# A change to a kernel

A Trainium2 kernel in Tile. Each change is traced through the code before it is run; then its result is given, and at the end why.

## The inputs

From the reference program:

~~~python
kernel_name = 'mk_gnn_resnorm_d2_gnn_r32_e14e48'
~~~

The reference program's inputs, by name, type and shape:

~~~text
x: float32 [3125, 64]
src: int32 [100000]
dst: int32 [100000]
edge_attr_3: float32 [100000, 3]
edge_weight1: float32 [100000, 1]
L0_gnn_Wi: float32 [128, 64]
L0_gnn_bi: float32 [128]
L0_gnn_Wq: float32 [4, 128, 128]
L0_gnn_bq: float32 [4, 128]
L0_gnn_Wk: float32 [4, 128, 128]
L0_gnn_bk: float32 [4, 128]
L0_gnn_Wv: float32 [4, 128, 128]
L0_gnn_bv: float32 [4, 128]
L0_gnn_Ws: float32 [4, 128, 128]
L0_gnn_bs: float32 [4, 128]
L0_gnn_Wbeta: float32 [4, 1, 384]
L0_gnn_ln_g: float32 [4, 128]
L0_gnn_ln_b: float32 [4, 128]
L0_gnn_W1: float32 [4, 512, 128]
L0_gnn_b1: float32 [4, 512]
L0_gnn_W2: float32 [4, 128, 512]
L0_gnn_b2: float32 [4, 128]
L0_gnn_Wo: float32 [64, 128]
L0_gnn_bo: float32 [64]
L1_gnn_mw1: float32 [144, 128]
L1_gnn_mb1: float32 [128]
L1_gnn_mw2: float32 [128, 64]
L1_gnn_mb2: float32 [64]
L1_gnn_uw1: float32 [128, 64]
L1_gnn_ub1: float32 [64]
L1_gnn_uw2: float32 [64, 64]
L1_gnn_ub2: float32 [64]
L1_gnn_ln_g: float32 [64]
L1_gnn_ln_b: float32 [64]
~~~

## The kernel

This version passes the check below. Parts that the changes do not touch are left out, as marked.

~~~python
from contextlib import ExitStack
import concourse.bass as bass
import concourse.tile as tile
from concourse import mybir
from concourse.masks import make_identity
from concourse._compat import with_exitstack
F32 = mybir.dt.float32
BF16 = mybir.dt.bfloat16
I32 = mybir.dt.int32
AF = mybir.ActivationFunctionType
ALU = mybir.AluOpType
AX = mybir.AxisListType
ET = mybir.EngineType
PSUM = bass.MemoryType.PSUM
DRAM = bass.MemoryType.DRAM
P = 128
N = 3125
NT = (N + P - 1) // P
NP = NT * P
E = 100000
EP = 125
EC = E // EP
IC = 2
IS = IC * P
NR = (E + IS - 1) // IS
SR = 4
ER = (NR + SR - 1) // SR * SR * IC
NI = NR + NT - 1
GC = 4
GS = GC * P
HEADS = 8
DH = 16
DX = DH + 1
HID = 128
IB = 16
BC = IB * IC
GB = BC // GC
NBAT = (NI + IB - 1) // IB
NIT = NBAT * IB
NCH = NIT * IC
NG = NCH // GC
NC = (NCH + P - 1) // P
NCP = NC * P
DT = 4
SPB = 16
CI = 164
CC = CI * IC
# ... lines 48 to 52 left out
ORDER = [i * IC + c for c in range(IC) for i in range(GC // IC)]
GH = GC // IC * HEADS
LAG = GB + 6
IN_TILE = "tile numbers are clamped to the node tiles when they are computed"
def bcast(ap, dims):
    return bass.AP(tensor=ap.tensor, offset=ap.offset, ap=dims)
class Consts:
    def __init__(self, nc, pool):
        self.ident = pool.tile([P, P], F32, name="ident")
        make_identity(nc, self.ident)
        self.iota = pool.tile([P, P], F32, name="iota")
        nc.gpsimd.iota(self.iota, pattern=[[1, P]], base=0, channel_multiplier=0,
                       allow_small_or_imprecise_dtypes=True)
        self.ones = pool.tile([P, P], F32, name="ones")
        nc.vector.memset(self.ones, 1.0)
        self.part = pool.tile([P, 1], F32, name="part")
        nc.gpsimd.iota(self.part, pattern=[[0, 1]], base=0, channel_multiplier=1,
                       allow_small_or_imprecise_dtypes=True)
def counting_sort(tc, k, dst, dst_c, src_c, w_c, ed_d):
    nc = tc.nc
    with tc.tile_pool(name="sort", bufs=1) as one, tc.tile_pool(name="sortw", bufs=3) as work, \
# ... lines 74 to 102 left out
        for c in range(0, EC, 100):
            nc.vector.tensor_tensor(
                hot_hi[:, c:c + 100, :],
                k.iota[:EP, :NT].unsqueeze(1).to_broadcast([EP, 100, NT]),
                hi_f[:, c:c + 100].unsqueeze(2).to_broadcast([EP, 100, NT]), op=ALU.is_equal)
        def hot_lo(c, n):
            t = work.tile([EP, n, P], BF16, name=f"hot_lo{n}")
            nc.vector.tensor_tensor(
                t, k.iota[:EP, :].unsqueeze(1).to_broadcast([EP, n, P]),
                lo_f[:, c:c + n].unsqueeze(2).to_broadcast([EP, n, P]), op=ALU.is_equal)
# ... lines 113 to 122 left out
        nc.vector.tensor_scalar(upper, k.iota, k.part, None, op0=ALU.is_gt)
# ... lines 124 to 128 left out
        nc.vector.tensor_tensor_scan(tend, tot, tot, 0.0, op0=ALU.add, op1=ALU.bypass)
# ... lines 130 to 134 left out
        before = one.tile([EP, EP], F32, name="before")
        nc.vector.tensor_scalar(before, k.iota[:EP, :EP], k.part[:EP], None, op0=ALU.is_lt)
        run_ps = ps1.tile([P, NT], F32, name="run_ps")
        nc.tensor.matmul(run_ps, k.ident, base, start=True, stop=False, skip_group_check=True)
        run = base
        for c in range(0, EC, GC):
# ... lines 141 to 145 left out
            nc.vector.tensor_scalar(hot_t, lo_row, k.part, None, op0=ALU.is_equal)
            t = hot_lo(c, GC)
            rank = work.tile([EP, 2, GC], F32, name="rank")
            for i in range(GC):
# ... lines 150 to 152 left out
                nc.tensor.matmul(run_ps, t[:, i, :], hot_hi[:, c + i, :], start=False,
                                 stop=False, skip_group_check=True)
                run = work.tile([P, NT], F32, name="run")
                nc.scalar.copy(run, run_ps)
                same = work.tile([EP, EP], F32, name="same")
                nc.vector.scalar_tensor_tensor(
                    same, node_row[:, i * EP:(i + 1) * EP], dst_f[:, c + i:c + i + 1], before,
                    op0=ALU.is_equal, op1=ALU.mult, accum_out=rank[:, 0, i:i + 1])
                at = work.tile([EP, NT], F32, name="at")
                nc.vector.scalar_tensor_tensor(
                    at, at_ps[:EP], 1.0, hot_hi[:, c + i, :],
                    op0=ALU.mult, op1=ALU.mult, accum_out=rank[:, 1, i:i + 1])
            slot = work.tile([EP, GC], I32, name="slot")
            nc.vector.tensor_add(slot, rank[:, 0, :], rank[:, 1, :])
            for i in range(GC):
                st = nc.gpsimd.indirect_dma_start(
                    out=ed_d.rearrange("r (s j) -> (r s) j", j=3),
                    out_offset=bass.IndirectOffsetOnAxis(ap=slot[:, i:i + 1], axis=0),
                    in_=rec[:, c + i, :], in_offset=None)
                tc.declare_no_dep(st.ins, group="scatter", reason="each edge has its own place")
                tc.add_to_no_dep_group("scatter", st.ins)
def order_edges(tc, k, edges, dst, dst_c, src_c, w_c, dram):
    nc = tc.nc
    ed_d = dram.tile([ER, 3 * P], I32, name="ed_d")
    with tc.tile_pool(name="order", bufs=1) as one, \
# ... lines 178 to 183 left out
        nc.vector.tensor_reduce(downs, down, axis=AX.X, op=ALU.add)
# ... lines 185 to 195 left out
def sort_edges(tc, k, ed_d, keep, dram, keep2):
    nc = tc.nc
    tg = keep.tile([1, NCP // IC], I32, name="tg")
    src_i = keep.tile([P, NCP], I32, name="src_i")
    dloc = keep.tile([P, NCP], F32, name="dloc")
    last = keep2.tile([P, 2, NCP - C0], F32, name="last")
    window = keep2.tile([1, NCP - C0], I32, name="window")
    begins_d = dram.tile([NIT, IS + 1], BF16, name="begins_d")
    chain_d = dram.tile([NBAT, 2 * (IB + 1)], BF16, name="chain_d")
    goes_on = keep.tile([1, NBAT], F32, name="goes_on")
# ... lines 206 to 212 left out
    with tc.tile_pool(name="sort2", bufs=1) as one, tc.tile_pool(name="sort2w", bufs=2) as work, \
            tc.tile_pool(name="sort2p", bufs=2, space=PSUM) as ps, \
            tc.tile_pool(name="sort2q", bufs=1, space=PSUM) as ps1:
        H = ER // IC // SR
# ... lines 217 to 219 left out
        step = one.tile([H, SR], F32, name="step")
        nc.vector.tensor_copy(step, first)
        less = one.tile([H, SR], F32, name="less")
        nc.vector.tensor_single_scalar(less, step, float(DT), op=ALU.is_lt)
# ... lines 224 to 226 left out
        nc.vector.tensor_reduce(n_low, less_ps, axis=AX.X, op=ALU.add)
        nc.vector.tensor_scalar(n_low, n_low, -1.0, 0.0, op0=ALU.add, op1=ALU.max)
        nc.vector.tensor_scalar_add(n_low, n_low, float(DT))
        nc.vector.tensor_scalar(step, step, k.part[:H], None, op0=ALU.add)
        diag = one.tile([H, SR, H], F32, name="diag")
        for c in range(SR):
            nc.vector.tensor_scalar(diag[:, c, :], k.ident[:H, :H], step[:, c:c + 1],
                                    float(c * H), op0=ALU.add, op1=ALU.add)
            nc.vector.tensor_mul(diag[:, c, :], diag[:, c, :], k.ident[:H, :H])
# ... lines 236 to 243 left out
        nc.vector.tensor_single_scalar(part_i, chunk, IC - 1, op=ALU.bitwise_and)
        nc.vector.tensor_single_scalar(chunk, chunk, IC.bit_length() - 1,
# ... lines 246 to 250 left out
        nc.vector.tensor_scalar(item, item, n_low, None, op0=ALU.add)
# ... lines 252 to 255 left out
        row = one.tile([P, NC], F32, name="row")
        for c in range(NC):
            upto = work.tile([P, SR * H], F32, name="upto", bufs=1)
            nc.vector.tensor_scalar(upto, steps, item[:, c:c + 1], None, op0=ALU.is_le,
                                    op1=ALU.add, accum_out=row[:, c:c + 1])
        nc.vector.tensor_scalar(row, row, -1.0, 0.0, op0=ALU.add, op1=ALU.max)
# ... lines 262 to 267 left out
        nc.vector.scalar_tensor_tensor(at_row, row, float(IC), part_f, op0=ALU.mult, op1=ALU.add)
        rec = one.tile([P, NC, P, 3], I32, name="rec")
        for c in range(NC):
            nc.gpsimd.indirect_dma_start(
                out=rec[:, c].rearrange("p s j -> p (s j)"), out_offset=None, in_=ed_d[:],
                in_offset=bass.IndirectOffsetOnAxis(ap=at_row[:, c:c + 1], axis=0))
        tdiag = one.tile([P, NC, P], F32, name="tdiag")
        for c in range(NC):
            nc.vector.tensor_scalar(tdiag[:, c, :], k.ident, tile_f[:, c:c + 1], None,
                                    op0=ALU.mult)
        for c in range(0, NC, GC):
# ... lines 279 to 283 left out
            nc.vector.tensor_scalar_min(tg[:, c * P // IC:(c + n) * P // IC],
                                        t_ps[:, :n * P:IC], float(NT - 1))
# ... lines 286 to 289 left out
        nc.vector.tensor_single_scalar(low_tile, tile_f, float(DT), op=ALU.is_lt)
        nc.vector.tensor_scalar_mul(tile_f, tile_f, float(P))
        nc.vector.tensor_sub(sl[:, 1], sl[:, 2], tile_f.unsqueeze(2).to_broadcast([P, NC, P]))
# ... lines 293 to 307 left out
        for c in range(NC):
            t_ps = ps.tile([P, 2, P], F32, name="t_ps")
            for j in range(2):
                nc.tensor.transpose(t_ps[:, j, :], sl[:, j, c, :], k.ident)
# ... lines 312 to 317 left out
        nc.vector.tensor_scalar(local, ins, -1000.0, 1000.0, op0=ALU.mult, op1=ALU.add)
        nc.vector.tensor_add(local, local, sl[:, 1, c0:])
        lo = one.tile([P, m], F32, name="lo")
        nc.vector.tensor_reduce(lo, local, axis=AX.X, op=ALU.min)
        nc.vector.tensor_scalar(lo, lo, float(P - DW), 0.0, op0=ALU.min, op1=ALU.max)
        nc.vector.tensor_sub(local, sl[:, 1, c0:], lo.unsqueeze(2).to_broadcast([P, m, P]))
        nc.vector.tensor_mul(ins, ins, low_tile[:, c0:].unsqueeze(2).to_broadcast([P, m, P]))
# ... lines 325 to 327 left out
        nc.vector.tensor_reduce(bad, wide.rearrange("p c s -> p (c s)"), axis=AX.X, op=ALU.max)
# ... lines 329 to 331 left out
        nc.vector.tensor_single_scalar(off, n_low, float(NIT - SPB * IB), op=ALU.is_lt)
# ... lines 333 to 335 left out
        n_bad = keep.tile([1, 1], I32, name="n_bad")
# ... lines 337 to 341 left out
        nc.vector.scalar_tensor_tensor(place[:, 0], place[:, 1], -float(P), sl[:, 0, c0:],
                                       op0=ALU.mult, op1=ALU.add)
        nc.vector.scalar_tensor_tensor(place[:, 1], place[:, 1], float(DW), local,
                                       op0=ALU.mult, op1=ALU.add)
        nc.vector.scalar_tensor_tensor(place[:, 1], place[:, 1], 1.0, ins,
                                       op0=ALU.add, op1=ALU.mult)
        nc.vector.tensor_scalar_add(place[:, 1], place[:, 1], -1.0)
        for c in range(m):
            t_ps = ps.tile([P, 2, P], F32, name="t_ps")
            for j in range(2):
                nc.tensor.transpose(t_ps[:, j, :], place[:, j, c, :], k.ident)
            nc.vector.tensor_copy(last[:, :, c * P:(c + 1) * P], t_ps)
        nc.vector.tensor_add(lo, lo, tile_f[:, c0:])
        for c in range(m):
            nc.vector.tensor_scalar(tdiag[:, c, :], k.ident, lo[:, c:c + 1], None, op0=ALU.mult)
# ... lines 357 to 359 left out
        nc.vector.tensor_scalar_min(window, w_ps[:, :m * P], float(DT * P - DW))
# ... lines 361 to 373 left out
        chain = one.tile([1, NBAT, 2, IB + 1], BF16, name="chain")
        nc.vector.memset(chain, -BIG)
        for d in range(3):
            col = one.tile([P, nb], F32, name=f"ccol{d}")
            if d < 2:
                nc.vector.tensor_reduce(col, begins[:, :, d:d + IS], axis=AX.X, op=ALU.min)
            else:
                nc.vector.tensor_copy(col, begins[:, :, 0])
            row_ps = ps.tile([1, nb, P], F32, name="crow")
            for b in range(nb):
                nc.tensor.transpose(row_ps[:, b, :], col[:, b:b + 1], k.ident)
            row = row_ps.rearrange("o n p -> o (n p)")[:, :NIT].rearrange(
                "o (n b) -> o n b", b=IB)
            if d == 0:
                nc.vector.tensor_copy(chain[:, :, 0, 1:], row)
            elif d == 1:
                nc.vector.tensor_copy(chain[:, :, 1, :IB - 1], row[:, :, :IB - 1])
            else:
                nc.vector.tensor_single_scalar(goes_on, row[:, :, 0], 0.0, op=ALU.is_equal)
        nc.sync.dma_start(chain_d.rearrange("n c -> (n c)").unsqueeze(0),
                          chain.rearrange("o n d b -> o (n d b)"))
    general = nc.values_load(n_bad[0:1, 0:1], min_val=0, max_val=P * 3)
    return dict(tg=tg, src_i=src_i, dloc=dloc, begins_d=begins_d, chain_d=chain_d,
                goes_on=goes_on, drow_d=drow_d, wrow_d=wrow_d, last=last, window=window,
# ... lines 398 to 405 stand in the diff
        self.into = [keep.tile([1, IB, HEADS], F32, name=f"into{i}") for i in range(2)]
        nc.vector.memset(self.into[1], -BIG)
# ... lines 408 to 414 stand in the diff
        nc.vector.tensor_copy(col, col_ps)
# ... lines 416 to 422 stand in the diff
                              row_ps.rearrange("o (b h) -> o b h", h=HEADS))
    def steps(self, n, alpha, ex):
        nc, work = self.tc.nc, self.work
        rows, after = self.rows[n % 2], self.rows[(n + 1) % 2]
        begins = work.tile([P, IS + 1], BF16, name="begins")
        nc.sync.dma_start(begins, bcast(self.s["begins_d"][n * IB:, :],
                                        [[IS + 1, IB], [0, HEADS], [1, IS + 1]]))
        chain = work.tile([1, 2, HEADS * (IB + 1)], BF16, name="chain")
        for d in range(2):
            nc.sync.dma_start(chain[:, d, :].rearrange("o (h b) -> o h b", h=HEADS),
# ... lines 433 to 449 stand in the diff
        nc.vector.tensor_copy(self.into[0].rearrange("o b h -> o h b"), state[:, :, :IB])
        nc.vector.tensor_copy(after[:, :, 0:1], state[:, :, IB:])
        col = yield from self.column(self.into[0])
        nc.vector.tensor_tensor_scan(fwd, begins[:, :IS], at_f, col, op0=ALU.add, op1=ALU.max)
        top = work.tile([P, IS], F32, name="top", bufs=1)
        def backward(init):
            nc.vector.tensor_tensor_scan(top[:, ::-1], begins[:, 1:][:, ::-1], fwd[:, ::-1], init,
                                         op0=ALU.add, op1=ALU.max)
        backward(-BIG)
        back = work.tile([1, HEADS, IB + 1], F32, name="back")
        nc.vector.memset(back[:, :, IB:], -BIG)
        yield from self.row(top[:, 0:1], back[:, :, :IB])
        flat = back.rearrange("o h b -> o (h b)")[:, ::-1]
        nc.vector.tensor_tensor_scan(flat, chain[:, 1, ::-1], flat, -BIG,
                                     op0=ALU.add, op1=ALU.max)
        nc.vector.tensor_copy(self.into[1][:, :IB - 1, :].rearrange("o b h -> o h b"),
                              back[:, :, 1:IB])
        col = yield from self.column(self.into[1])
        backward(col)
        nc.vector.tensor_sub(at_f, at_f, top)
        if n:
# ... lines 471 to 477 stand in the diff
        yield
        nc.scalar.activation(at_f, at_f, AF.Exp, scale=1.0 / DH ** 0.5)
# ... lines 480 to 496 stand in the diff
            nc.vector.tensor_scalar_add(self.scale, scale_ps, 1.0)
def tile_numbers(nc, tg, g, engines):
    i = g * GC // IC
    _, v = nc.values_load_multi_w_load_instructions(
        tg[0:1, i:i + TB], engines=engines, min_val=0, max_val=NT - 1,
        skip_runtime_bounds_check_because=IN_TILE)
    return v
def item_of(g, c):
    return (g * GC + c) // IC % TB
def node_rows(nc, s, g, work, bufs=2):
    row = work.tile([P, GS], BF16, name="hrow", bufs=bufs)
    nc.sync.dma_start(row, bcast(s["drow_d"][g * GC:, :], [[0, P], [1, GS]]))
    return row
def hot_rows(nc, k, row, work, bufs=2):
    hot = work.tile([P, GS], BF16, name="hrows", bufs=bufs)
    nc.vector.tensor_scalar(hot, row, k.part, None, op0=ALU.is_equal)
    return hot
def hot_cols(nc, k, s, g, work, bufs=2):
    hot = work.tile([P, GC, P], F32, name="hcols", bufs=bufs)
    nc.vector.tensor_tensor(
        hot, k.iota.unsqueeze(1).to_broadcast([P, GC, P]),
        s["dloc"][:, g * GC:(g + 1) * GC].unsqueeze(2).to_broadcast([P, GC, P]), op=ALU.is_equal)
    return hot
def parts(nc, work, x, out):
    rest = x
    for i in range(3):
        nc.scalar.copy(out[:, :, i, :], rest)
        if i < 2:
            left = work.tile([P, GC, HID], F32, name=f"left{i}")
            nc.gpsimd.tensor_sub(left[:, :x.shape[1]], rest, out[:, :, i, :])
            rest = left[:, :x.shape[1]]
def gather(nc, s, table, g, out, order=range(GC)):
    for x, c in enumerate(order):
        i = g * GC + c
        nc.gpsimd.indirect_dma_start(
            out=out[:, x, :], out_offset=None, in_=table[:],
            in_offset=bass.IndirectOffsetOnAxis(ap=s["src_i"][:, i:i + 1], axis=0))
def moments(tc, x, eps, work):
# ... lines 535 to 541 left out
    nc.scalar.activation(rstd, mv[:, :, 1], AF.Sqrt, bias=eps)
# ... lines 543 to 545 left out
    nc = tc.nc
    for t in range(t0, t1):
        nc.vector.tensor_scalar(out[:, t, :], x[:, t, :], mv[:, t, 0:1], rstd[:, t:t + 1],
                                op0=ALU.subtract, op1=ALU.mult)
def over_tiles(row, n):
    return row.unsqueeze(1).to_broadcast([P, n, row.shape[-1]])
def row_tile(nc, pool, row, name, bufs=None):
    n = row.shape[-1]
    t = pool.tile([P, n], F32, name=name, bufs=bufs)
# ... lines 555 to 565 stand in the diff
        if g >= AHEAD:
            gather_rows(nc, s, a, g)
        if kept == "load":
            hots[g] = work.tile([P, GS], BF16, name="hrows", bufs=4)
            nc.sync.dma_start(hots[g], a["hrows_d"][g])
        else:
            rows[g] = node_rows(nc, s, g, work, 3)
    def one_hot(g):
        if kept != "load":
            hots[g] = hot_rows(nc, k, rows.pop(g), work)
        if kept == "store":
            nc.sync.dma_start(a["hrows_d"][g], hots[g])
    def columns(g):
        if kept == "load":
            cols[g] = work.tile([P, GC, P], F32, name="hcols", bufs=4)
            nc.sync.dma_start(cols[g], a["hcols_d"][g])
    def select(g):
# ... lines 583 to 589 stand in the diff
                                 a["q"][:, bass.ds(tn["PE"][item_of(g, c)], 1), i, :],
                                 start=(i == 0), stop=(i == 2))
    def scores(g):
        n, b = divmod(g, GB)
        if b == 0:
            exs[n, "alpha"] = work.tile([P, IC, IB * HEADS], F32, name="alpha")
        kvg = a["kvg"][g % AHEAD]
        qk = work.tile([P, GC, HID], F32, name="qk", bufs=1)
        nc.vector.tensor_mul(qk, qs.pop(g), kvg[:, :, :HID])
        nc.vector.tensor_reduce(
            exs[n, "alpha"][:, :, b * GH:(b + 1) * GH],
            qk.rearrange("p (c i) (h d) -> p c (i h) d", c=IC, d=DH), axis=AX.X, op=ALU.add)
        evs[g] = work.tile([P, GC, HEADS, DX], F32, name="ev", bufs=LAG + 3)
        nc.scalar.copy(evs[g][:, :, :, :DH],
                       kvg[:, :, HID:].rearrange("p c (h d) -> p c h d", d=DH))
        if b == GB - 1:
            exs[n] = work.tile([P, IC, IB * HEADS], F32, name="ex")
            todo.append((n, maxima.steps(n, exs.pop((n, "alpha")), exs[n])))
    def advance():
        if todo:
# ... lines 610 to 612 left out
            except StopIteration:
                scales[n] = maxima.scale
                todo.pop(0)
    def weights(g):
        n, b = divmod(g, GB)
        ex = exs[n][:, :, b * GH:(b + 1) * GH]
        e = evs[g].rearrange("p (c i) h d -> p c (i h) d", c=IC)
        nc.vector.tensor_mul(e[:, :, :, :DH], e[:, :, :, :DH],
                             ex.unsqueeze(3).to_broadcast([P, IC, GH, DH]))
        nc.scalar.copy(e[:, :, :, DH], ex)
        if kept != "load":
            cols[g] = hot_cols(nc, k, s, g, work)
        if kept == "store":
# ... lines 626 to 633 stand in the diff
                             ev[:, ORDER.index(c)].rearrange("p h d -> p (h d)"),
                             start=(c % IC == 0), stop=(c % IC == IC - 1))
    def add(g):
        n, b = divmod(g, GB)
        if g % GT == 0:
            tn["DVE"] = tile_numbers(nc, s["tg"], g, [ET.DVE])
        if b == 0 and n:
            o = acc[:, bass.ds(tn["DVE"][item_of(g, 0)], 1), :, :].rearrange(
                "p t h d -> p (t h) d")
            nc.vector.tensor_mul(o, o, scales[n].unsqueeze(2).to_broadcast([P, HEADS, DX]))
        s_ps = sums.pop(g)
        for c in range(0, GC, IC):
            o = acc[:, bass.ds(tn["DVE"][item_of(g, c)], 1), :, :].rearrange(
                "p t h d -> p t (h d)")
            nc.vector.tensor_add(
                o, o, s_ps[:, c // IC:c // IC + 1].rearrange("p t h d -> p t (h d)"))
    done = 0
    def others(upto):
        nonlocal done
        upto = max(done, int(upto))
        for step in beside[done:upto]:
            step()
        done = upto
    turns = range(-3, ng + LAG + 2)
    per_turn = len(beside) / (ng + 4)
    def at(g, step):
        if 0 <= g < ng:
# ... lines 661 to 670 stand in the diff
        advance()
# ... lines 672 to 773 stand in the diff
    with tc.tile_pool(name="countw", bufs=3) as work, \
            tc.tile_pool(name="countp", bufs=2, space=PSUM) as ps:
        done = 0
        for c in range(NCH - CC, NCH):
            j = c - C0
            at_c = c - NCH + CC
            if at_c % TB == 0:
                n = min(TB, NCH - c)
                _, at = nc.values_load_multi_w_load_instructions(
                    s["window"][0:1, j:j + n], engines=[ET.DVE], min_val=0, max_val=DT * P - DW,
                    skip_runtime_bounds_check_because="windows are clamped when computed")
            hot_l = work.tile([P, P], BF16, name="hot_l")
            nc.gpsimd.tensor_scalar(hot_l, iota[:, :P], s["last"][:, 0, j:j + 1], None,
                                    op0=ALU.is_equal)
            hot_w = work.tile([P, NT * DW], BF16, name="hot_w")
            nc.vector.tensor_scalar(hot_w, iota, s["last"][:, 1, j:j + 1], None,
# ... lines 790 to 793 left out
            o = cnt[:, :, bass.ds(at[at_c % TB], DW)]
            nc.vector.tensor_add(o, o, c_ps)
            upto = len(beside) * (at_c + 1) // CC
            for step in beside[done:upto]:
                step()
            done = upto
        for d in range(DT):
            for t in range(0, NT, GC):
                n = min(GC, NT - t)
                t_ps = ps.tile([P, GC, P], F32, name="ct_ps")
                for i in range(n):
                    nc.tensor.transpose(t_ps[:, i, :], cnt[:, t + i, d * P:(d + 1) * P], k.ident)
# ... lines 806 to 809 left out
                nc.scalar.activation(log[:, :n], t_ps[:, :n], AF.Relu, bias=minus)
                nc.scalar.activation(log[:, :n], log[:, :n], AF.Ln, bias=k.ones[:, 0:1])
                nc.vector.scalar_tensor_tensor(none[:, :n], log[:, :n], DH ** 0.5, none[:, :n],
                                               op0=ALU.mult, op1=ALU.add)
                nc.sync.dma_start(mask_d[d, :, t * P:(t + n) * P],
                                  none[:, :n].rearrange("p i e -> p (i e)"))
def counters(tc, pool):
    nc = tc.nc
    cnt = pool.tile([P, NT, DT * P], F32, name="cnt")
    nc.gpsimd.memset(cnt, 0.0)
    iota_i = pool.tile([P, NT * DW], I32, name="iota_i")
    nc.gpsimd.iota(iota_i, pattern=[[1, NT * DW]], base=0, channel_multiplier=0)
    iota = pool.tile([P, NT * DW], BF16, name="iota_b")
    nc.vector.tensor_copy(iota, iota_i)
    return cnt, iota
def attention(tc, k, s, a, l):
    nc = tc.nc
    nc.gpsimd.memset(a["acc"], 0.0)
    def pools(name, batches, dense):
# ... lines 829 to 841 stand in the diff
        pools("all", NBAT, False)
BLOCKS = [range(t, min(t + GC, NT)) for t in range(0, NT, GC)]
def project(tc, k, a, ht, work, ps, tiles):
    nc = tc.nc
    wcat, bcat = a["wcat"], a["bcat"]
    n = len(tiles)
    t0 = tiles[0]
    for i, t in enumerate(tiles):
# ... lines 850 to 854 left out
        nc.scalar.copy(a["v"][:, t, :, :DH], kv[:, HID:].rearrange("p (h d) -> p h d", d=DH))
    x_ps = ps.tile([P, GC * P], F32, name="x_ps", bufs=1)
    nc.tensor.matmul(x_ps[:, :n * P], wcat[:, :HID], ht[:, :n * P], start=True, stop=True)
    nc.scalar.activation(a["kt"][:, t0 * P:(t0 + n) * P], x_ps[:, :n * P], AF.Identity,
                         bias=a["bqk"][:, 0:1])
def project_rest(tc, k, a, ht, work, ps, tiles):
    nc = tc.nc
    wcat, bcat = a["wcat"], a["bcat"]
    n = len(tiles)
    t0 = tiles[0]
    ts = slice(t0, t0 + n)
    q = work.tile([P, GC, HID], F32, name="q")
    xr = work.tile([P, GC, HID], F32, name="xr")
    for i, t in enumerate(tiles):
# ... lines 869 to 873 left out
    if t0 == 0:
        x_ps = ps.tile([P, GC * P], F32, name="x_ps", bufs=1)
        nc.tensor.matmul(x_ps[:, :DT * P], wcat[:, 2 * HID:3 * HID], ht[:, :DT * P],
                         start=True, stop=True)
        for j in range(2):
            nc.vector.tensor_scalar(a["qz"][:, j, :], x_ps[:, :DT * P], a["bqk"][:, 1:2],
                                    a["odd"][:, j:j + 1], op0=ALU.add, op1=ALU.mult)
    t_ps = ps.tile([P, GC, P], F32, name="t_ps")
    for i in range(n):
        nc.tensor.transpose(t_ps[:, i, :], ht[:, i * P:(i + 1) * P], k.ident)
    h = work.tile([P, GC, P], F32, name="h_out")
    nc.scalar.copy(h[:, :n], t_ps[:, :n])
    nc.sync.dma_start(a["h_d"][:, ts, :], h[:, :n])
    nc.sync.dma_start(a["xr_d"][:, ts, :], xr[:, :n])
    for i, t in enumerate(tiles):
        row_sum(nc, work, xr[:, i, :], a["w_xr"], a["logit_xr"][:, t:t + 1])
def row_sum(nc, work, x, w, out):
    xw = work.tile([P, HID], F32, name="xw")
    nc.vector.tensor_tensor_reduce(out=xw, in0=x, in1=w, scale=1.0, scalar=0.0, op0=ALU.mult,
                                   op1=ALU.add, accum_out=out)
# ... lines 894 to 896 left out
def out_of_first(tc, k, w, a, ht, work, ps, tiles):
    nc = tc.nc
    n = len(tiles)
# ... lines 900 to 902 left out
    xs = a["x1"][:, tiles[0]:tiles[0] + n, :]
# ... lines 904 to 916 left out
def inverse_root(nc, work, x, y):
# ... lines 918 to 922 left out
    nc.vector.tensor_scalar(y.bitcast(I32), i, -1.0, float(0x5f3759df), op0=ALU.mult, op1=ALU.add)
    t = work.tile([P, GC], F32, name="newton")[:, :n]
    for _ in range(3):
        nc.vector.scalar_tensor_tensor(t, y, -0.5, y, op0=ALU.mult, op1=ALU.mult)
        nc.vector.tensor_mul(t, t, v)
        nc.vector.scalar_tensor_tensor(y, t, 1.5, y, op0=ALU.add, op1=ALU.mult)
def node_stage(tc, k, s, w, l, a, eps, dram):
    nc = tc.nc
    acc = a["acc"]
    with tc.tile_pool(name="nodeo", bufs=1) as wp, tc.tile_pool(name="nodew", bufs=2) as work, \
# ... lines 933 to 949 left out
        def load(b):
            h_in[b] = work.tile([P, GC, HID], F32, name="h_in", bufs=3)
            ts = slice(BLOCKS[b][0], BLOCKS[b][-1] + 1)
            nc.sync.dma_start(h_in[b][:, :len(BLOCKS[b])], a["h_d"][:, ts, :])
        load(0)
        load(1)
        out = wp.tile([P, NT, HID], F32, name="out")
        rden = wp.tile([P, NT, HEADS], F32, name="rden")
        nc.vector.tensor_scalar_add(rden, acc[:, :, :, DH], 1e-16)
        nc.vector.reciprocal(rden, rden)
        logit = wp.tile([P, NT], F32, name="logit")
        for t in range(0, NT, BT):
            ts = slice(t, t + BT)
            nc.vector.tensor_mul(
                out[:, ts, :].rearrange("p t (h d) -> p (t h) d", d=DH),
                acc[:, ts, :, :DH].rearrange("p t h d -> p (t h) d"),
                rden[:, ts, :].rearrange("p t h -> p (t h)").unsqueeze(2).to_broadcast(
                    [P, BT * HEADS, DH]))
# ... lines 968 to 977 left out
        nc.scalar.activation(beta, logit, AF.Exp, scale=-1.0)
# ... lines 979 to 981 left out
        def mix(b):
            n = len(BLOCKS[b])
            ts = slice(BLOCKS[b][0], BLOCKS[b][0] + n)
            if b + 2 < len(BLOCKS):
                load(b + 2)
# ... lines 987 to 991 left out
            for i, t in enumerate(BLOCKS[b]):
                nc.vector.scalar_tensor_tensor(h[:, i, :], d[:, i, :], beta[:, t:t + 1],
                                               h[:, i, :], op0=ALU.mult, op1=ALU.add)
# ... lines 995 to 1003 left out
        def expand(b):
            n = len(BLOCKS[b])
            h = norm.pop(b)
            t_ps = ps.tile([P, GC, P], F32, name="t_ps")
            for i in range(n):
                nc.tensor.transpose(t_ps[:, i, :], h[:, i, :], k.ident)
            ht = work.tile([P, GC * P], F32, name="ht", bufs=len(BLOCKS))
            nc.scalar.activation(ht[:, :n * P], t_ps[:, :n].rearrange("p i e -> p (i e)"),
                                 AF.Identity, scale=lng, bias=lnb)
            u = work.tile([P, 4, GC * P], F32, name="u")
            for f in range(4):
# ... lines 1015 to 1017 left out
                nc.scalar.activation(u[:, f, :n * P], u_ps[:, :n * P], AF.Gelu,
                                     bias=b1[:, f:f + 1])
            ht_in[b], u_of[b] = ht, u
        def contract(b):
            n = len(BLOCKS[b])
            ht, u = ht_in[b], u_of.pop(b)
# ... lines 1024 to 1027 left out
            nc.vector.scalar_tensor_tensor(ht[:, :n * P], f_ps[:, :n * P], b2, ht[:, :n * P],
                                           op0=ALU.add, op1=ALU.add)
# ... lines 1030 to 1040 left out
        if l < 3:
            for g in range(AHEAD):
                gather_rows(nc, s, a, g)
            for b, tiles in enumerate(BLOCKS):
                project_rest(tc, k, a, ht_in[b], work, ps, tiles)
def networks(tc, k, w, eps, consts, dram, out):
    nc = tc.nc
    a = dict(h_d=dram.tile([P, NT, HID], F32, name="h_d"),
             xr_d=dram.tile([P, NT, HID], F32, name="xr_d"),
             kv_d=dram.tile([NP, 2 * HID], F32, name="kv_d0"),
             hrows_d=dram.tile([SPB * GB, P, GS], BF16, name="hrows_d"),
             hcols_d=dram.tile([SPB * GB, P, GC, P], F32, name="hcols_d"))
    with tc.tile_pool(name="net0", bufs=1) as hp:
# ... lines 1054 to 1057 left out
        a["v"] = hp.tile([P, NT, HEADS, DX], F32, name="v")
        nc.vector.memset(a["v"][:, :, :, DH:], 1.0)
        a["kt"] = hp.tile([P, NP], F32, name="kt")
        a["qz"] = hp.tile([P, 2, DT * P], F32, name="qz")
# ... lines 1062 to 1067 left out
        nc.vector.tensor_scalar(a["odd"][:, 0:1], a["odd"][:, 1:], -1.0, 1.0, op0=ALU.mult,
                                op1=ALU.add)
        ed_d = order_edges(tc, k, w["edges"], w["dst"], w["dst_c"], w["src_c"], w["w_c"], dram)
        with tc.tile_pool(name="in0", bufs=1) as one, tc.tile_pool(name="in0w", bufs=2) as work:
# ... lines 1072 to 1080 left out
            s["mask_d"] = dram.tile([DT, P, NP], F32, name="mask_d")
            def enter(tiles):
                t, n = tiles[0] * P, len(tiles) * P
# ... lines 1084 to 1088 left out
                nc.scalar.activation(ht[:, :n], h_ps[:, :n], AF.Gelu, bias=bi)
                project(tc, k, a, ht, work, ps, tiles)
                project_rest(tc, k, a, ht, work, ps, tiles)
            with tc.tile_pool(name="in0p", bufs=1, space=PSUM) as ps:
                count_edges(tc, k, s, s["mask_d"], first, minus,
                            [lambda tiles=tiles: enter(tiles) for tiles in BLOCKS])
        with tc.tile_pool(name="net0acc", bufs=1) as ap:
            a["acc"] = ap.tile([P, NT, HEADS, DX], F32, name="acc")
# ... lines 1097 to 1115 left out
def second_network(tc, k, s, w, x1, eps, dram, out):
# ... lines 1117 to 1119 left out
    with tc.tile_pool(name="net1", bufs=1) as one:
# ... lines 1121 to 1124 left out
        with tc.tile_pool(name="pre1", bufs=1) as wp, tc.tile_pool(name="pre1w", bufs=3) as work, \
# ... lines 1126 to 1129 left out
            for t in range(0, NT, GC):
                n = min(GC, NT - t)
                t_ps = ps.tile([D, GC, P], F32, name="t_ps")
                for i in range(n):
                    nc.tensor.transpose(t_ps[:, i, :], x1[:, t + i, :], k.ident)
                nc.scalar.copy(xt[:, t * P:(t + n) * P],
                               t_ps[:, :n, :].rearrange("p i e -> p (i e)"))
            for t in range(NT):
                ab_ps = ps.tile([P, 2, HID], F32, name="ab_ps")
                nc.tensor.matmul(ab_ps, xt[:, t * P:(t + 1) * P], mab, start=True, stop=True)
                at = work.tile([P, HID], F32, name="at")
                nc.scalar.copy(at, ab_ps[:, 0, :])
                nc.sync.dma_start(a_d[t * P:(t + 1) * P, :], at)
# ... lines 1143 to 1147 left out
        with tc.tile_pool(name="msg", bufs=1) as wp, tc.tile_pool(name="msgw", bufs=3) as work, \
# ... lines 1149 to 1162 left out
            for g in range(NG):
                if g % GT == 0:
                    tn = tile_numbers(nc, s["tg"], g, [ET.PE, ET.DVE])
                if g % 4 == 0:
                    rb = work.tile([P, GS], F32, name="rb", bufs=2)
                    nc.sync.dma_start(rb, bcast(s["wrow_d"][g * GC:, :],
                                                [[GS, 4], [0, 32], [1, GS]]))
                    nc.scalar.activation(rb, rb, AF.Square, bias=centre)
                    nc.scalar.activation(rb, rb, AF.Exp, scale=-4.5)
# ... lines 1172 to 1175 left out
                m_ps = ps.tile([P, GC, HID], F32, name="m_ps")
                for c in range(GC):
                    nc.tensor.matmul(m_ps[:, c, :], rb[:, c * P:(c + 1) * P], wr[:, g % 4, :],
                                     start=True, stop=False)
                    for i in range(3):
                        nc.tensor.matmul(m_ps[:, c, :], hot_n[:, c * P:(c + 1) * P],
# ... lines 1182 to 1184 left out
                nc.vector.tensor_add(m[:, :, :HID], ag, m_ps)
                nc.scalar.activation(m[:, :, :HID], m[:, :, :HID], AF.Silu)
                s_ps = ps.tile([P, GC // IC, HID + 1], F32, name="s_ps", bufs=2)
                for c in range(GC):
                    nc.tensor.matmul(s_ps[:, c // IC, :], hot_s[:, c, :], m[:, c, :],
                                     start=(c % IC == 0), stop=(c % IC == IC - 1))
                for c in range(0, GC, IC):
                    a = acc[:, bass.ds(tn[item_of(g, c)], 1), :]
                    nc.vector.tensor_add(a, a, s_ps[:, c // IC:c // IC + 1, :])
        with tc.tile_pool(name="upd", bufs=1) as wp, tc.tile_pool(name="updw", bufs=2) as work, \
# ... lines 1195 to 1213 left out
            for t in range(0, NT, GC):
                n = min(GC, NT - t)
                t_ps = ps.tile([P, GC, P], F32, name="t_ps", bufs=2)
                for i in range(n):
                    nc.vector.tensor_scalar_mul(acc[:, t + i, :HID], acc[:, t + i, :HID],
                                                rcnt[:, t + i:t + i + 1])
                    nc.tensor.transpose(t_ps[:, i, :], acc[:, t + i, :HID], k.ident)
# ... lines 1221 to 1309 left out
~~~

## The check

Each version is built for the chip and then run in the instruction-level simulator with its race detector on. The run must end, and the outputs must be finite and agree with the reference within bounds. A version can fail by a data race, a semaphore race, a deadlock, NaN or inf, wrong values, a read of memory that it has not written, or a refusal by the build. The simulator fills memory that was never written with NaN and refuses most reads of bytes that still belong to an earlier tile. Tile gives a tile its slot at its first write; tiles of one tag take their slots in the order in which the code first writes them, while other ready work may be reordered; a deadlock over slots is found when the kernel is built.

## Change 1, to the kernel above

~~~diff
--- before.py
+++ after.py
@@ -398,8 +398,8 @@
                 general=general)
 GT = TB * IC // GC
 class Maxima:
-    def __init__(self, tc, k, s, keep, ps, work):
-        self.tc, self.k, self.s, self.ps, self.work = tc, k, s, ps, work
+    def __init__(self, tc, k, s, keep, rooms, work):
+        self.tc, self.k, self.s, self.rooms, self.work = tc, k, s, rooms, work
         nc = tc.nc
         self.rows = [keep.tile([1, HEADS, IB + 1], F32, name=f"rows{i}") for i in range(2)]
         nc.vector.memset(self.rows[0], -BIG)
@@ -408,7 +408,7 @@
         self.scale = None
     def column(self, row):
         nc = self.tc.nc
-        col_ps = self.ps.tile([P, 1], F32, name="m_ps")
+        col_ps = self.rooms[2][:, :1]
         nc.tensor.transpose(col_ps, row.rearrange("o b h -> o (b h)"), self.k.ident[:1, :1])
         yield
         col = self.work.tile([P, 1], F32, name="col")
@@ -416,7 +416,7 @@
         return col
     def row(self, col, out):
         nc = self.tc.nc
-        row_ps = self.ps.tile([1, P], F32, name="m_ps")
+        row_ps = self.rooms[2][:1, :]
         nc.tensor.transpose(row_ps, col, self.k.ident)
         yield
         nc.vector.tensor_copy(out.rearrange("o h b -> o b h"),
@@ -433,17 +433,17 @@
                               bcast(self.s["chain_d"][n:, d * (IB + 1):],
                                     [[0, 1], [0, HEADS], [1, IB + 1]]))
         at = work.tile([P, IC, P], F32, name="at", bufs=1)
-        t_ps = self.ps.tile([P, IC, P], F32, name="m_ps")
         for c in range(IC):
-            nc.tensor.transpose(t_ps[:, c, :], alpha[:, c, :], self.k.ident)
+            nc.tensor.transpose(self.rooms[c], alpha[:, c, :], self.k.ident)
         yield
-        nc.scalar.copy(at, t_ps)
+        for c in range(IC):
+            nc.scalar.copy(at[:, c, :], self.rooms[c])
         at_f = at.rearrange("p c s -> p (c s)")
         yield
         fwd = work.tile([P, IS], F32, name="fwd", bufs=1)
         nc.vector.tensor_tensor_scan(fwd, begins[:, :IS], at_f, -BIG, op0=ALU.add, op1=ALU.max)
         yield from self.row(fwd[:, IS - 1:], rows[:, :, 1:])
-        state = work.tile([1, HEADS, IB + 1], F32, name="state")
+        state = work.tile([1, HEADS, IB + 1], F32, name="state", bufs=1)
         nc.vector.tensor_tensor_scan(state.rearrange("o h b -> o (h b)"), chain[:, 0, :],
                                      rows.rearrange("o h b -> o (h b)"), -BIG,
                                      op0=ALU.add, op1=ALU.max)
@@ -471,7 +471,7 @@
             gain = work.tile([1, HEADS], F32, name="gain")
             nc.vector.tensor_sub(gain, rows[:, :, 0], back[:, :, 0])
             nc.vector.tensor_scalar(gain, gain, self.s["goes_on"][:, n:n + 1], None, op0=ALU.mult)
-            node = work.tile([1, P], F32, name="node")
+            node = work.tile([1, P], F32, name="node", bufs=1)
             c = n * BC
             nc.vector.tensor_scalar(node, self.k.iota[0:1, :], self.s["dloc"][0:1, c:c + 1], None,
                                     op0=ALU.is_equal)
@@ -480,17 +480,17 @@
         if n:
             nc.scalar.activation(gain, gain, AF.Exp, scale=1.0 / DH ** 0.5)
         yield
-        t_ps = self.ps.tile([P, IC, P], F32, name="m_ps")
         for c in range(IC):
-            nc.tensor.transpose(t_ps[:, c, :], at[:, c, :], self.k.ident)
+            nc.tensor.transpose(self.rooms[c], at[:, c, :], self.k.ident)
         if n:
             nc.vector.tensor_scalar_add(gain, gain, -1.0)
         yield
-        nc.scalar.copy(ex, t_ps)
+        for c in range(IC):
+            nc.scalar.copy(ex[:, c, :], self.rooms[c])
         yield
         self.scale = None
         if n:
-            scale_ps = self.ps.tile([P, HEADS], F32, name="m_ps")
+            scale_ps = self.rooms[2][:, :HEADS]
             nc.tensor.matmul(scale_ps, node, gain, start=True, stop=True)
             yield
             self.scale = work.tile([P, HEADS], F32, name="scale")
@@ -555,11 +555,11 @@
     nc.sync.dma_start(t, bcast(row, [[0, P], [1, n]]))
     return t
 BT = 5
-def edge_sums(tc, k, s, a, batches, beside, kept, keep, work, ps, pm):
+def edge_sums(tc, k, s, a, batches, beside, kept, rooms, keep, work, ps):
     nc = tc.nc
     ng = batches * GB
     acc = a["acc"]
-    maxima = Maxima(tc, k, s, keep, pm, work)
+    maxima = Maxima(tc, k, s, keep, [room[:, -P:] for room in rooms[:3]], work)
     todo, exs, scales, tn = [], {}, {}, {}
     rows, hots, qs, evs, cols, sums = {}, {}, {}, {}, {}, {}
     def fetch(g):
@@ -583,7 +583,7 @@
         if g % GT == 0:
             tn["PE"] = tile_numbers(nc, s["tg"], g, [ET.PE])
         hot = hots.pop(g)
-        qs[g] = ps.tile([P, GC, HID], F32, name="q_ps", bufs=2)
+        qs[g] = ps.tile([P, GC, HID], F32, name="q_ps", bufs=1)
         for x, c in enumerate(ORDER):
             for i in range(3):
                 nc.tensor.matmul(qs[g][:, x, :], hot[:, c * P:(c + 1) * P],
@@ -626,8 +626,8 @@
             nc.sync.dma_start(a["hcols_d"][g], cols[g])
     def by_node(g):
         ev, hot = evs.pop(g), cols.pop(g)
-        name = ["s_ps", "d_ps0", "d_ps1"][g % 3 if g >= ng - GB else 0]
-        room = ps.tile([P, NS * P], F32, name=name, bufs=1)
+        room = g % 3 if g >= ng - GB else 0
+        room = rooms[room] if room else ps.tile([P, GS], F32, name="s_ps", bufs=1)
         sums[g] = room[:, :GC // IC * HEADS * DX].rearrange("p (i h d) -> p i h d", h=HEADS, d=DX)
         for c in range(GC):
             nc.tensor.matmul(sums[g][:, c // IC], hot[:, c, :],
@@ -661,10 +661,10 @@
             step(g)
     for g in turns:
         at(g + 3, fetch)
+        at(g, scores)
         at(g - LAG - 2, add)
         at(g + 2, one_hot)
         others(per_turn * (g + 0.5))
-        at(g, scores)
         at(g + 1, select)
         advance()
         others(per_turn * (g + 1))
@@ -672,102 +672,133 @@
         at(g - LAG + 1, columns)
         at(g - LAG, weights)
         at(g - LAG - 1, by_node)
-PAIRS = [(0, 2), (1, 3), (4, 6), (5, 7)]
-NS = 4
-def dense_steps(tc, k, s, a, keep, work, ps):
+QUADS = 2
+NS = 3
+HALVES = [range(0, NT // 2), range(NT // 2, NT)]
+UNIT = 15
+def dense_steps(tc, k, s, a, rooms, keep, work, ps):
     nc = tc.nc
     v, kt, qz = a["v"], a["kt"], a["qz"]
-    chunks = [(c, min(NS, NT - c)) for c in range(0, NT, NS)]
-    units = [(d, pair) for d in range(DT) for pair in PAIRS]
-    live = {}
+    chunks = [[(c, min(NS, half[-1] + 1 - c)) for c in half[::NS]] for half in HALVES]
+    units = [(d, y, x) for d in range(DT) for y in range(QUADS) for x in range(2)]
+    live, tops, outs = {}, {}, {}
     dense = keep.tile([P, DT, HEADS, DX], F32, name="dense")
-    av = ps.tile([P, len(PAIRS), P], F32, name="av", bufs=1)
+    av = ps.tile([P, 2, P], F32, name="av", bufs=1)
     nc.vector.memset(av, 0.0)
     def scores(u, j):
-        d, pair = units[u]
-        c, n = chunks[j]
+        d, y, x = units[u]
+        c, n = chunks[x][j]
         if j == 0:
-            live[u] = dict(mx=work.tile([P, 2, len(chunks)], F32, name="mx"), sm=[], s_ps={},
-                           t_ps={}, pt={})
+            live[u] = dict(mx=work.tile([P, 4, len(BEGIN)], F32, name="mx"), sm=[], t_ps={}, pt={})
         mask = work.tile([P, NS * P], F32, name="mask", bufs=2)
         nc.sync.dma_start(mask[:, :n * P], s["mask_d"][d, :, c * P:(c + n) * P])
-        s_ps = [ps.tile([P, NS * P], F32, name=f"d_ps{i}", bufs=1) for i in range(2)]
-        for i, h in enumerate(pair):
-            r = slice(h // 2 * 32, h // 2 * 32 + 32)
-            nc.tensor.matmul(s_ps[i][:, :n * P], qz[r, h % 2, d * P:(d + 1) * P],
+        for i in range(4):
+            r = slice(i * 32, i * 32 + 32)
+            nc.tensor.matmul(rooms[i][:, :n * P], qz[r, y, d * P:(d + 1) * P],
                              kt[r, c * P:(c + n) * P], start=True, stop=True)
-        live[u]["s_ps"][j] = s_ps, mask
-    def masked(u, j):
-        n = chunks[j][1]
-        s_ps, mask = live[u]["s_ps"].pop(j)
-        sm = work.tile([P, 2, NS * P], F32, name="sm", bufs=9)
-        live[u]["sm"].append(sm)
-        for i in range(2):
+        live[u]["mask"] = mask
+    def masked(u, j, heads):
+        n = chunks[units[u][2]][j][1]
+        mask = live[u]["mask"]
+        if heads[0] == 0:
+            sm = work.tile([P, 4, n * P], F32, name=f"sm{n}", bufs=6 if n == NS else 1)
+            live[u]["sm"].append(sm)
+        for i in heads:
             nc.vector.tensor_tensor_reduce(
-                out=sm[:, i, :n * P], in0=s_ps[i][:, :n * P], in1=mask[:, :n * P], scale=1.0,
-                scalar=-3.0e38, op0=ALU.add, op1=ALU.max, accum_out=live[u]["mx"][:, i, j:j + 1])
+                out=live[u]["sm"][j][:, i], in0=rooms[i][:, :n * P], in1=mask[:, :n * P],
+                scale=1.0, scalar=-3.0e38, op0=ALU.add, op1=ALU.max,
+                accum_out=live[u]["mx"][:, i, j:j + 1])
     def maxima(u):
-        top = work.tile([P, 2], F32, name="dtop")
-        nc.vector.tensor_reduce(top, live[u]["mx"], axis=AX.X, op=ALU.max)
+        d, y, x = units[u]
+        if (y, x) == (0, 0):
+            tops[d] = work.tile([P, 2, QUADS, 4], F32, name="dtop")
+        top = tops[d][:, x, y, :]
+        nc.vector.tensor_reduce(top, live[u]["mx"][:, :, :len(chunks[x])], axis=AX.X, op=ALU.max)
         nc.vector.tensor_scalar(top, top, -1e20, -1.0 / DH ** 0.5, op0=ALU.max, op1=ALU.mult)
-        live[u]["top"] = top
     def exps(u, j, i):
-        n = chunks[j][1]
+        d, y, x = units[u]
         sm = live[u]["sm"][j]
-        nc.scalar.activation(sm[:, i, :n * P], sm[:, i, :n * P], AF.Exp,
-                             scale=1.0 / DH ** 0.5, bias=live[u]["top"][:, i:i + 1])
-    def turn(u, i):
-        t_ps = ps.tile([P, 2, 2, P], F32, name="pt_ps", bufs=1)
-        for x in range(min(2, NT - 2 * i)):
-            t = 2 * i + x
-            sm = live[u]["sm"][t // NS]
-            for y in range(2):
-                nc.tensor.transpose(t_ps[:, x, y, :], sm[:, y, t % NS * P:(t % NS + 1) * P],
-                                    k.ident)
-        live[u]["t_ps"][i] = t_ps
-    def turned(u, i):
-        n = min(2, NT - 2 * i)
-        pt = work.tile([P, 2, 2, P], F32, name="pt")
-        nc.scalar.copy(pt[:, :n], live[u]["t_ps"].pop(i)[:, :n])
-        live[u]["pt"][i] = pt
-    def weigh(u, i):
-        d, pair = units[u]
-        pt = live[u]["pt"].pop(i)
-        for x in range(min(2, NT - 2 * i)):
-            t = 2 * i + x
-            for y, h in enumerate(pair):
-                r = (2 * x + y) * 32
-                nc.tensor.matmul(av[r:r + DX, u % len(PAIRS), :], v[:, t, h, :], pt[:, x, y, :],
-                                 start=(i == 0), stop=(t + 2 >= NT))
+        nc.scalar.activation(sm[:, i], sm[:, i], AF.Exp, scale=1.0 / DH ** 0.5,
+                             bias=tops[d][:, x, y, i:i + 1])
+    def turn(u, t):
+        t_ps = ps.tile([P, 4, P], F32, name="pt_ps", bufs=1)
+        sm = live[u]["sm"][t // NS]
+        for i in range(4):
+            nc.tensor.transpose(t_ps[:, i, :], sm[:, i, t % NS * P:(t % NS + 1) * P], k.ident)
+        live[u]["t_ps"][t] = t_ps
+    def turned(u, t):
+        pt = work.tile([P, 4, P], F32, name="pt")
+        nc.scalar.copy(pt, live[u]["t_ps"].pop(t))
+        live[u]["pt"][t] = pt
+    def weigh(u, t):
+        d, y, x = units[u]
+        pt = live[u]["pt"].pop(t)
+        for i in range(4):
+            nc.tensor.matmul(av[i * 32:i * 32 + DX, u % 2, :], v[:, HALVES[x][t], 2 * i + y, :],
+                             pt[:, i, :], start=(t == 0), stop=(t == len(HALVES[x]) - 1),
+                             skip_group_check=True)
+    def keep_sums(u):
+        d, y, x = units[u]
+        if (y, x) == (0, 0):
+            outs[d] = work.tile([P, QUADS * 2, P], F32, name="dout", bufs=1)
+        nc.scalar.copy(outs[d][:, 2 * y + x, :], av[:, u % 2, :])
+        live.pop(u)
+    def scale(d):
+        top = tops[d]
+        least = work.tile([P, QUADS, 4], F32, name="least")
+        nc.vector.tensor_tensor(least, top[:, 0], top[:, 1], op=ALU.min)
+        nc.vector.tensor_sub(top, least.unsqueeze(1).to_broadcast([P, 2, QUADS, 4]), top)
+        nc.scalar.activation(top, top, AF.Exp)
     def result(d):
-        out = work.tile([P, len(PAIRS), P], F32, name="dout", bufs=1)
-        nc.scalar.copy(out, av)
-        t_ps = ps.tile([P, len(PAIRS), 2, 2, 32], F32, name="pt_ps", bufs=1)
-        for j in range(len(PAIRS)):
-            nc.tensor.transpose(t_ps[:, j].rearrange("p x y d -> p (x y d)"), out[:, j, :],
-                                k.ident)
-        o = dense[:, d].rearrange("p (a y b) d -> p a b y d", a=2, b=2)
-        for a_ in range(2):
-            nc.scalar.copy(o[:, a_], t_ps[:, 2 * a_:2 * a_ + 2, 0, :, :DX])
-            nc.vector.tensor_add(o[:, a_], o[:, a_], t_ps[:, 2 * a_:2 * a_ + 2, 1, :, :DX])
-    NH = (NT + 1) // 2
-    NC_ = len(chunks)
+        out = outs.pop(d)
+        t_ps = ps.tile([P, QUADS, 2, 4, 32], F32, name="pt_ps", bufs=1)
+        for j in range(QUADS * 2):
+            nc.tensor.transpose(t_ps[:, j // 2, j % 2].rearrange("p i d -> p (i d)"),
+                                out[:, j, :], k.ident)
+        top = tops.pop(d)
+        o = dense[:, d].rearrange("p (i y) d -> p y i d", y=2)
+        part = work.tile([P, QUADS, 4, DX], F32, name="dpart", bufs=1)
+        for y in range(QUADS):
+            for x, to in enumerate((o, part)):
+                nc.vector.tensor_mul(to[:, y], t_ps[:, y, x, :, :DX],
+                                     top[:, x, y].unsqueeze(2).to_broadcast([P, 4, DX]))
+        for y in range(QUADS):
+            nc.vector.tensor_add(o[:, y], o[:, y], part[:, y])
+    BEGIN = [0, 3, 6, 9, 12]
+    EXPS = 14
+    TURN = 18
     def slot(i):
-        def due(at, count, step):
-            u, j = divmod(i - at, 15)
-            if 0 <= u < len(units) and j < count:
-                step(u, j)
-        due(19, NH, weigh)
-        due(0, 2 * NC_, lambda u, j: scores(u, j // 2) if j % 2 == 0 else None)
-        due(18, NH, turned)
-        due(15, 2 * NC_, lambda u, j: exps(u, j // 2, j % 2))
-        due(17, NH, turn)
-        due(1, 2 * NC_, lambda u, j: masked(u, j // 2) if j % 2 == 0 else None)
-        due(14, 1, lambda u, j: maxima(u))
-        due(19 + NH, 1, lambda u, j: result(units[u][0]) if u % len(PAIRS) == len(PAIRS) - 1
+        def due(at, step):
+            u, left = divmod(i - at, UNIT)
+            if left == 0 and 0 <= u < len(units):
+                step(u)
+        def each(at, step, count):
+            for u in range(max(0, (i - at) // UNIT - 2), min(len(units), (i - at) // UNIT + 1)):
+                t = i - at - u * UNIT
+                if 0 <= t < count(u):
+                    step(u, t)
+        def tiles(u):
+            return len(HALVES[units[u][2]])
+        each(TURN + 2, weigh, tiles)
+        for j, at in enumerate(BEGIN):
+            due(at, lambda u: scores(u, j) if j < len(chunks[units[u][2]]) else None)
+        each(TURN + 1, turned, tiles)
+        each(EXPS, lambda u, t: [exps(u, n // 4, n % 4) for n in range(20) if n * 13 // 20 == t
+                                 and n // 4 < len(chunks[units[u][2]])], lambda u: 13)
+        each(TURN, turn, tiles)
+        for j, at in enumerate(BEGIN):
+            for later in range(2):
+                due(at + 1 + (later if j < 4 else 0),
+                    lambda u: masked(u, j, [2 * later, 2 * later + 1])
+                    if j < len(chunks[units[u][2]]) else None)
+        due(EXPS - 1, maxima)
+        due(TURN + 2 + len(HALVES[1]), keep_sums)
+        last = len(units) // DT - 1
+        due(EXPS + 2, lambda u: scale(units[u][0]) if u % (last + 1) == last else None)
+        due(TURN + 3 + len(HALVES[1]), lambda u: result(units[u][0]) if u % (last + 1) == last
             else None)
-        due(19 + NH, 1, lambda u, j: live.pop(u))
-    return dense, [lambda i=i: slot(i) for i in range(15 * (len(units) - 1) + 20 + NH)]
+    return dense, [lambda i=i: slot(i)
+                   for i in range(UNIT * (len(units) - 1) + TURN + 4 + len(HALVES[1]))]
 def count_edges(tc, k, s, mask_d, first, minus, beside):
     nc = tc.nc
     cnt, iota = first
@@ -829,13 +860,14 @@
         with tc.tile_pool(name=name + "k", bufs=1) as keep, \
                 tc.tile_pool(name=name + "w", bufs=2) as work, \
                 tc.tile_pool(name=name + "p", bufs=1, space=PSUM) as ps:
+            rooms = [ps.tile([P, GS], F32, name=f"room{i}") for i in range(4)]
             if dense:
-                sums, beside = dense_steps(tc, k, s, a, keep, work, ps)
-                edge_sums(tc, k, s, a, batches, beside, "load" if l else "store", keep, work, ps,
-                          ps)
+                sums, beside = dense_steps(tc, k, s, a, rooms, keep, work, ps)
+                edge_sums(tc, k, s, a, batches, beside, "load" if l else "store", rooms, keep,
+                          work, ps)
                 nc.vector.tensor_copy(a["acc"][:, :DT], sums)
             else:
-                edge_sums(tc, k, s, a, batches, [], None, keep, work, ps, ps)
+                edge_sums(tc, k, s, a, batches, [], None, rooms, keep, work, ps)
     with tc.If(s["general"] == 0) as arm:
         pools("some", SPB, True)
     with arm.Else():
~~~

### Trace

**Step 1. The hunks.**
- Maxima constructor, `column`, `row`: the PSUM tag `m_ps` goes; `self.rooms[2]` slices replace it.
- `steps`: transposes go to `self.rooms[c]`, with one copy per c; `state` and `node` get bufs=1; `scale_ps` is `rooms[2][:, :HEADS]`.
- `edge_sums`: takes `rooms`; Maxima gets `room[:, -P:]` of three rooms; `q_ps` drops to bufs=1; `by_node` uses `rooms[1]`, `rooms[2]` in the last batch.
- Turn order: `scores` moves before `add` and `one_hot`.
- Dense part: 4 heads at a time, two halves of the 25 tiles, 16 units 15 slots apart, new shapes for `sm`, `dtop` and `dout`, new `least` and `dpart` tags, a new `scale` step.
- `attention`: allocates four `room` tiles.

**Step 2. PSUM space.** Each room is [128, 512] fp32, 2 KiB, one bank: 4. `q_ps` is 4*128 fp32, 1 bank. `s_ps` 1, `av` [P,2,P] is 1 KiB padded to 1, `pt_ps` 1. The sum is 8 of 8, so the pool fits.

**Step 3. Do two users of one room overwrite each other?** Dense scores write `rooms[i][:, :n * P]` with n at most 3: columns 0..383. Maxima has columns 384..511. `by_node` writes 2*8*17 = 272 columns, which overlap the scores. With ng = 128, GB = 8, LAG = 14, the first `by_node` on a room is g >= 120, at turn g + 15 = 135 or later. `per_turn = len(beside) / (ng + 4)` exhausts `beside` when g + 1 = 132, turn 131. No dense step comes after that, so the overlap is harmless.

**Step 4. Is `q_ps` with one slot a cycle?** Turn -1 runs `select(0)`. Turn 0 runs `scores(0)`, which pops and reads it, then `select(1)`. The move of `at(g, scores)` ahead of `select` is what closes it. `ev` has 17 slots: `scores(g)` needs ev g-17 released by `by_node(g-17)`, which is at turn g-2. This holds.

**Step 5. `state` and `node` with bufs=1.** `advance` runs only the head of `todo`, so batch n+1 writes them after batch n's reads are coded. No wait runs backwards.

**Step 6. Score rooms in the dense part.** Half 0 has tiles 0..11, chunks at 0,3,6,9 with n = 3. Half 1 has 12..24, chunks 12,15,18,21 with n = 3 and 24 with n = 1. `scores` run at slots 0,3,6,9,12 of a unit; `masked` reads heads 0,1 one slot later and heads 2,3 two slots later, or both at 13 for j = 4. The next write is at slot 3 (or 15 for the next unit), after all reads. Heads are 2i + y; `qz[r, y]`, `v[..., 2 * i + y, :]` and `"p (i y) d -> p y i d"` agree.

**Step 7. `sm` slots.** Tag `sm3` has 6. Unit 0 writes at 1,4,7,10 and its last transposes are at 20,23,26,29. Unit 1 writes at 16,19,22,25; the write at 22 needs the chunk freed at 20, and the one at 25 the chunk freed at 23. Unit 2 at 31 and 34 needs those of 26 and 29. Tag `sm1` is written at 28, freed at 45, written next at 58. No slot deadlock.

**Step 8. `av`.** `weigh` runs at slots 20..31 or 20..32; `keep_sums` is at 20 + 13 = 33; the next unit starts at 35 in the other half of `av`. A start matmul clears bits, not data, per bank and quadrant, as the Trainium skill's PSUM page states, so the finished half survives and no other group is open. Rows 17..31 of each quadrant keep the memset zero. Closed.

**Step 9. Who reads and writes `tops[d]`?** `maxima` at slot EXPS - 1 = 13 stores -max/4 in `tops[d][:, x, y, :]`. `exps` reads `bias=tops[d][:, x, y, i:i + 1]`. `scale` replaces the whole tile: `nc.vector.tensor_sub(top, least..., top)` and `nc.scalar.activation(top, top, AF.Exp)`. Is `scale` coded after the last `exps` of that d?

`exps` is spread by `n * 13 // 20 == t` over t = 0..12, from EXPS = 14: slots 14..26 of the unit. `scale` is due at `EXPS + 2`, slot 16, for u % 4 == 3. Take u = 3 (d 0, y 1, x 1), base 45:
- Slot 58: `maxima(3)`.
- Slot 59, t = 0: n = 0, 1. Slot 60, t = 1: n = 2, 3. Slot 61, t = 2: n = 4 (52 // 20 = 2).
- Slot 61, later in `slot`: `scale(0)` overwrites `tops[0]`.
- Slot 62, t = 3: n = 5 and 6 (65 // 20 = 78 // 20 = 3), which are chunk 1, heads 1 and 2. It continues to slot 71 with n = 19.

So n = 5..19 take a bias of exp(least - top), a number in 0..1, instead of -max/4. Unit 2 ends its exps at 30 + 26 = 56 and is spared. The first five of the twenty exponentials of unit 3 have the right bias, the other fifteen a wrong one. The same happens for units 7, 11 and 15.

**Step 10. Does anything cancel it?** Tile orders the accesses as coded: `scale` writes after the early exps and the later exps wait for that write, so this is no race. `result` multiplies the whole sum of (y 1, x 1) by one factor exp(least - top), which fits the old bias only. Within one destination, chunk 0 (and head 0 of chunk 1) carry exp((s - max)/4), the rest exp(s/4 + about 0..1). The ratio is exp(max/4 + that bias). The denominator is column DH of the same sums, so the division normalises the whole but not the relative weights. Four heads of the first 512 nodes get distorted attention, in every layer where this arm runs. The values stay finite unless s/4 is near 88; masked entries still give 0, since their addend is hugely negative, though the line that sets it is left out.

**Step 11. Remaining places.** `dtop` has two slots; d+1 first writes at 60(d+1) + 13 and d's last read is in `result` at 45 + 34 = 79 of its own base, so two live at once fit. `dout` with one slot: unit 4 writes at 60 + 33 = 93, read of d 0 at 79. Fine. `least` is SBUF with legal operands, and `t_ps` is the one PSUM input of its multiplies.

One open point is Maxima's K = 1 transposes into `rooms[2]` beside the score matmul of row tile 64 into the same bank. The Trainium skill's PSUM page says two TensorE writes from different row tiles into one bank can collide, and tile order alone does not prevent that. Whether the K = 1 operation runs as a small row tile is not shown, so this is only possible.

**Step 12. Weighing.** The possible bank collision depends on tiling that the printed lines do not fix. The premature `scale` occurs on every schedule, because program order fixes it, and gives finite but wrong attention weights in a quarter of the dense units. The forecast is wrong values, with a bank conflict as the lesser alternative.

Verdict before the run: it gives wrong values (chance of passing: 6 in 100).

### Result

The version failed with a data race.

~~~text
PsumBankConflict: PSUM bank conflict (core 0): PE WRITE(room2_17201) and the earlier PE WRITE(room2_17201) both use PSUM bank 2, partitions 0-31, and nothing orders them: the earlier instruction is PE instruction #1478 and engine PE is only synchronized with PE instructions through #1470. PSUM collision: two Tensor Engine matmuls from different row tiles (stationary operands at SBUF partitions 0 and 64, tiling mode 32x128) write the same PSUM bank quadrant (partitions 0-127 and 0-127) without ordering. The PE array runs different row tiles of one tiling mode concurrently; on trn2 this is NRT error 1004 (PSUM_COLLISION) at 4 or more fp32 columns per matmul and silently wrong sums at 1-2 columns.
Prior Instruction I-18305 :  PE Matmult wait:S[DVE_49]>=3811 out=[dt.float32@room2_17201_set+384:[[512, 128], [1, 1]]] in=[dt.float32@ident_60_set:[[128, 1], [1, 1]], dt.float32@into0_17209_set:[[128, 1], [1, 128]]] start_tensor_calc=True stop_tensor_calc=True is_transpose=True tile_size=(32, 128) tile_position=(0, 0) 
Current Instruction I-18344 :  PE Matmult out=[dt.float32@room2_17201_set:[[512, 128], [1, 384]]] in=[dt.float32@kt_87_set+205184:[[3200, 32], [1, 384]], dt.float32@qz_88_set+66048:[[1024, 32], [1, 128]]] start_tensor_calc=True stop_tensor_calc=True tile_size=(32, 128) tile_position=(64, 0)  update:S[PE_49]+=4
~~~

## Trying a fix

Step 11's open point: I-18305, a K = 1 transpose at tile_position (0, 0), and I-18344, at (64, 0), write room2_17201. `rooms[2]` in Maxima must be the room of row tile 0. Steps 9 and 10 add `scale` at `EXPS + 2`, before the last `exps` at `EXPS + 12`.

~~~diff
--- before.py
+++ after.py
@@ -560,5 +560,5 @@
     ng = batches * GB
     acc = a["acc"]
-    maxima = Maxima(tc, k, s, keep, [room[:, -P:] for room in rooms[:3]], work)
+    maxima = Maxima(tc, k, s, keep, [rooms[i][:, -P:] for i in (1, 2, 0)], work)
     todo, exs, scales, tn = [], {}, {}, {}
     rows, hots, qs, evs, cols, sums = {}, {}, {}, {}, {}, {}
@@ -795,5 +795,5 @@
         due(TURN + 2 + len(HALVES[1]), keep_sums)
         last = len(units) // DT - 1
-        due(EXPS + 2, lambda u: scale(units[u][0]) if u % (last + 1) == last else None)
+        due(EXPS + 13, lambda u: scale(units[u][0]) if u % (last + 1) == last else None)
         due(TURN + 3 + len(HALVES[1]), lambda u: result(units[u][0]) if u % (last + 1) == last
             else None)
~~~

The K = 1 transposes and the scale matmul now share `rooms[0]` only with scores of row tile 0, so queue order suffices. The full-height transposes use rooms 1 and 2, in another tiling mode. `scale` runs at slot 27 of its unit, after the last exponential at 26 and before `result` at 34. No space is added. The remaining risk is a conflict between tiling modes, or another fault that the race hid; passing is likelier. Chance of passing: 82 in 100.

The patched version passed the check.

The run confirms the two hunks together; neither was tested alone, and the patched version was not run on a chip. The room swap cures the bank conflict without new order; the later `scale` keeps the change whole. The forecast's "share `rooms[0]` only with scores of row tile 0" is false: `row` also puts 128-partition transposes there, so "The full-height transposes use rooms 1 and 2" holds for `steps` alone.

## Why change 1 failed

The deciding rule is in the message: different row tiles of one tiling mode that write one bank quadrant need synchronization, and disjoint columns do not help. It names error 1004 at 4 or more columns and silently wrong sums at 1 or 2 (this pair on a chip: not run).

Before the change, `m_ps` was a tile of its own. For `scale`, a tile rewritten in place needs all readers of its old value coded first.

The trace in hindsight. Step 11 reached the right place but left it as "only possible", since "Whether the K = 1 operation runs as a small row tile is not shown". The code and the message show it: the transposed row, which is the stationary operand, and `self.k.ident[:1, :1]` each cover one partition at start 0, the score operand with i = 2 covers 32 at start 64, and the Trainium skill's TensorE page takes the row tile from the operands' start partition in 32-row strips.

Step 3 compared columns ("Maxima has columns 384..511") and closed on disjoint bytes, though it concerns a shared bank.

Step 4 reaches a true end by a false reason: `at(g, scores)` stood ahead of `at(g + 1, select)` before the change too, and the diff only moves it ahead of `add`, `one_hot` and the first `others`. With that standing order the single `q_ps` slot has no cycle.

Step 12 then repeated that the printed lines do not fix the tiling and ranked the bank conflict second; a race is raised while the program runs, before outputs are compared.

Step 9 holds on the early `scale`. One number beside it is off: unit 2 is in half 0 with four chunks, so its last exponential (n = 15) is at slot 53, not 56; it is spared either way. The early `scale` would likely give wrong values (not run alone). The patched version lacks it.

To carry over. When a change merges PSUM tiles so that two kinds of matmul share one bank, compare the start partitions and heights of their stationary operands, not just their columns; different row tiles of one tiling mode that write one bank quadrant need a synchronization beyond PE queue order.
